# A change to a kernel

A Trainium2 kernel in raw Bass. Each change is traced through the code before it is run; then its result is given, and at the end why.

## The inputs

From the reference program:

~~~python
kernel_name = 'mk_xattn_ffn_d1_seqx_r2_6088c4'
~~~

The reference program's inputs, by name, type and shape:

~~~text
x: float32 [2, 2048, 512]
ctx_1024: float32 [2, 128, 512]
mask_Bx1xSxS2_fk0: float32 [2, 1, 2048, 128]
L0_xattn_wq_w: float32 [512, 512]
L0_xattn_wq_b: float32 [512]
L0_xattn_wk_w: float32 [512, 512]
L0_xattn_wk_b: float32 [512]
L0_xattn_wv_w: float32 [512, 512]
L0_xattn_wv_b: float32 [512]
L0_xattn_wo_w: float32 [512, 512]
L0_xattn_wo_b: float32 [512]
L0_ffn_w_freq_real: float32 [512, 512]
L0_ffn_w_freq_imag: float32 [512, 512]
L0_ffn_bias: float32 [512]
~~~

## The kernel

This version passes the check below. Parts that the changes do not touch are left out, as marked.

~~~python
from contextlib import ExitStack
import concourse.bass as bass
from concourse import mybir
ALU = mybir.AluOpType
ACT = mybir.ActivationFunctionType
AX = mybir.AxisListType
F32 = mybir.dt.float32
F32R = mybir.dt.float32r
F16 = mybir.dt.float16
D = 512
NB = 2
S = 2048
KEYS = 128
CH = 256
NC = NB * S // CH
NS = 4 * NC
V0, V1 = 2, NS + 16
NEG = 1e9
MASK_SCALE = 1e-9 / 32.0 ** 0.5 / 8.0
EPS = 1e-5
NX = 7
NM = 4
NT = 2
NZ = 3
NO = 8
SQ = 8.0
SO = 16.0
# ... lines 28 to 71 left out
def stats_slot(c, t):
    return 3 + t if c == 4 else 4 * (c - 4) + 2 + t
def small_slot(c):
    return 2 if c == 3 else 4 * (c - 3)
def hi_slot(c):
    return 3 if c == 3 else 5 if c == 4 else 4 * (c - 3)
def lo_slot(c):
    return 3 if c == 3 else 4 * (c - 3) + 2
def bo_slot(c):
    return c + 5 if c < 5 else 4 * (c - 3) + 3
def build(nc, x, xt, ctx_in, mask, wq, bq, wk, bk, wv, bv, wo, bo, lparts, tables, bf, eye, sums, pick, out):
    fills, front, slots = plan()
    at = {f: n for n, f in enumerate(fills)}
    with ExitStack() as stack:
        def sem(name):
            return stack.enter_context(nc.semaphore(name))
        base = 16512
        top = nc.sbuf_usable_end
        stack.enter_context(nc.sbuf_tensor("arena", [128, (top - base) // 4 - 16], F32))
        pos = [base]
        def sb(name, shape, dt, where=None):
            n = 2 if dt == F16 else 4
            for s in shape[1:]:
                n *= s
            n = (n + 31) // 32 * 32
            a = pos[0] if where is None else where
            if where is None:
                pos[0] += n
            assert a + n <= top, (name, a + n, top)
            return nc.alloc_sbuf_tensor_at(name, shape, dt, offset=a), a
        xs, _ = sb("xs", [128, NX, 2, D], F32)
        xtr, _ = sb("xtr", [128, NT, 4, CH], F32)
        xth, _ = sb("xth", [128, 2, 4, CH], F16)
        xtl, _ = sb("xtl", [128, 2, 4, CH], F16)
        srow, _ = sb("srow", [128, 2, CH], F16)
        wz, _ = sb("wz", [128, D], F16)
        stok, _ = sb("stok", [128, 2, 2, 128], F32)
        wqh, _ = sb("wqh", [128, 4, D], F16)
        wql, _ = sb("wql", [128, 4, D], F16)
        woh, _ = sb("woh", [128, 4, D], F16)
        wol, _ = sb("wol", [128, 4, D], F16)
        qh, _ = sb("qh", [128, 2, 4, CH], F16)
        ql, _ = sb("ql", [128, 2, 4, CH], F16)
        qs0, a_qs = sb("qs0", [128, 4, 4, CH], F16)
        qs1, _ = sb("qs1", [128, 4, 4, CH], F16)
        qs = [qs0, qs1]
        ks, _ = sb("ks", [128, 4, 4, NB, KEYS], F16)
        vs, _ = sb("vs", [128, NB, D], F32)
        ident, _ = sb("ident", [128, 128], F32)
        ms, _ = sb("ms", [128, NM, 2, KEYS], F32)
        zs, _ = sb("zs", [128, NZ, 2, 4, KEYS], F32)
        pt, a_pt = sb("pt", [128, 2, 4, CH], F32)
        rec, a_rec = sb("rec", [128, 2, CH], F32)
        rzb, _ = sb("rzb", [128, 2, 8, 32], F32)
# ... lines 126 to 128 left out
        x1, a_x1 = sb("x1", [128, NO, D], F32)
        x1nh, _ = sb("x1nh", [128, 2, D], F16)
        x1nl, _ = sb("x1nl", [128, 2, D], F16)
        x1h, _ = sb("x1h", [128, 2, 4, 128], F16)
        x1l, _ = sb("x1l", [128, 2, 4, 128], F16)
        mh, _ = sb("mh", [128, 4, D], F16)
        ml, _ = sb("ml", [128, 4, D], F16)
        assert pos[0] == a_x1 + 32768
        tb, _ = sb("tb", [128, 4, D // 2], F32)
        od, _ = sb("od", [128, 2, D // 2], F32)
        mf, _ = sb("mf", [128, D], F32)
        bob, _ = sb("bob", [128, D], F32)
        bfb, _ = sb("bfb", [128, D], F32)
        selh, _ = sb("selh", [128, 128], F16)
        selb, _ = sb("selb", [128, 128], F32)
        bkc, _ = sb("bkc", [128, 4], F32)
        half, _ = sb("half", [128, 2, 2], F32)
        st1, _ = sb("st1", [128, 2, 6], F32)
        ag1, _ = sb("ag1", [128, 2, 2, 2], F32)
        ve1, _ = sb("ve1", [128, 2], F32)
        rs1, _ = sb("rs1", [128, 4, 2], F32)
        h16, _ = sb("h16", [128, 2, 2], F16)
        st2, _ = sb("st2", [128, 2, 6], F32)
        ag2, _ = sb("ag2", [128, 2, 2], F32)
        ve2, _ = sb("ve2", [128, 2], F32)
        rs2, _ = sb("rs2", [128, NO], F32)
        stu, _ = sb("stu", [128, 6], F32)
        agu, _ = sb("agu", [128, 2], F32)
        nmin, _ = sb("nmin", [128, 4, 8], F32)
        nbias, _ = sb("nbias", [128, 4, 8], F32)
        zsum, _ = sb("zsum", [128, 4, 8], F32)
        rz, _ = sb("rz", [128, 4, 8], F32)
        us, a_us = sb("us", [128, 4, D], F32)
        wvs, a_wv = sb("wvs", [128, 4, D], F32)
        wks, _ = sb("wks", [128, 4, D], F32, a_pt)
        cxs, _ = sb("cxs", [128, NB, D], F32, a_ch)
        cxt, _ = sb("cxt", [128, 4, NB, KEYS], F32, a_cl)
        kbd, _ = sb("kbd", [128, 2, 4, 4, KEYS], F16, a_qs)
        bvb, _ = sb("bvb", [128, D], F32, a_cn)
        bqb, _ = sb("bqb", [128, D], F32, a_rec)
        kh, _ = sb("kh", [128, 4, NB, KEYS], F16)
        kl, _ = sb("kl", [128, 4, NB, KEYS], F16)
        lp, _ = sb("lp", [128, 16, 512], F32, a_x1)
        wqs, _ = sb("wqs", [128, 4, D], F32, a_us)
        wos, _ = sb("wos", [128, 4, D], F32, a_wv)
        bank = [stack.enter_context(nc.psum_tensor(f"bank{i}", [128, 512], F32)) for i in range(8)]
        A, PB, CX, G = bank[0:2], bank[2:4], bank[4], bank[5:8]
        d_x = [sem(f"d_x{i}") for i in range(NX)]
        d_m = [sem(f"d_m{i}") for i in range(NM)]
        d_q = [sem(f"d_q{i}") for i in range(2)]
        d_o = [sem(f"d_o{i}") for i in range(NO)]
        d_eye, d_cx, d_wv, d_wo, d_bb = (sem(f"d_{n}") for n in ("eye", "cx", "wv", "wo", "bb"))
# ... lines 181 to 183 left out
        d_ks, kb_hi, kb_lo, p_kz = sem("d_ks"), sem("kb_hi"), sem("kb_lo"), sem("p_kz")
        d_xt = [sem(f"d_xt{i}") for i in range(NT)]
        d_lp = [sem(f"d_lp{i}") for i in range(4)]
        d_t2 = [sem(f"d_t2{i}") for i in range(2)]
        g_done, sc_done, pt_done, pv_done = (sem(n) for n in ("g_done", "sc_done", "pt_done", "pv_done"))
        g_hi, ex_done, pt_copied, ch_done = (sem(n) for n in ("g_hi", "ex_done", "pt_copied", "ch_done"))
        w_hi, rc_done = sem("w_hi"), sem("rc_done")
        h1_done, h2_done, st_done, wz_hi = (sem(n) for n in ("h1_done", "h2_done", "st_done", "wz_hi"))
        g_free, tt_done, eq_done, mn_done = (sem(n) for n in ("g_free", "tt_done", "eq_done", "mn_done"))
        rz_done, cn_done, s1_done, a1_done, s2_done, a2_done, w_lo = (
            sem(n) for n in ("rz_done", "cn_done", "s1_done", "a1_done", "s2_done", "a2_done", "w_lo"))
        u_done, wz_lo, l0_done, m_hi, m_lo, b_zero, l2_done = (sem(n) for n in ("u_done", "wz_lo", "l0_done", "m_hi", "m_lo", "b_zero", "l2_done"))
        p_l1, p_l2, p_zero = (sem(n) for n in ("p_l1", "p_l2", "p_zero"))
        p_const, p_ms, p_nb, p_cl, p_st, p_xb, p_r2, p_x1b, p_sm, l_done, p_rz = (
            sem(n) for n in ("p_const", "p_ms", "p_nb", "p_cl", "p_st", "p_xb", "p_r2", "p_x1b", "p_sm", "l_done", "p_rz"))
        hi_count = {}
        for n, f in enumerate(fills):
            if f[0] in ("Q", "U", "M", "K", "W1"):
                hi_count[n] = len(hi_count) + 1
        def tile_of(c, t):
            return 2 * c + t
        x_d = x.rearrange("b (c t p) d -> p (b c) t d", t=2, p=128)
        m_d = mask.rearrange("b o (c t p) k -> p (b o c) t k", t=2, p=128)
        o_d = out.rearrange("b (n p) d -> p (b n) d", p=128)
        def w_view(w):
            return w.rearrange("(k p) n -> p k n", p=128)
        def stack_head(eng, c, j):
            for k, src in enumerate((qh, ql, qh)):
                eng.dma_start(qs[c % 2][32 * k:32 * k + 32, :, j, :],
                              src[32 * j:32 * j + 32, c % 2, :, :]).then_inc(d_q[c % 2], 16)
        def stack_k(eng, between):
            for k in range(3):
                if k == 2:
                    eng.wait_ge(g_free, at["K", 1] + 1)
                else:
                    eng.wait_ge(g_hi, hi_count[at["K", 1]])
                src = kl if k == 2 else kh
                for j in range(4):
                    eng.dma_start(ks[32 * k:32 * k + 32, :, j, :, :],
                                  src[32 * j:32 * j + 32, :, :, :]).then_inc(d_ks, 16)
                between[k]()
        def row(v):
            return v.rearrange("(o n) -> o n", o=1).broadcast_to([128, D])
        block = stack.enter_context(nc.Block())
        @block.sync
        def _(sp):
            def load_x(c):
                if c >= NX:
                    sp.wait_ge(g_free, at["WO", c - NX, 1] + 1)
                sp.dma_start(xs[:, c % NX], x_d[:, c]).then_inc(d_x[c % NX], 16)
            def load_xt(c):
                if c == NT:
                    sp.wait_ge(l0_done, 1)
                elif c > NT:
                    sp.wait_ge(p_l1, c - NT)
                sp.dma_start(xtr[:, c % NT], xt[:, c]).then_inc(d_xt[c % NT], 16)
            def load_mask(c):
                if c >= NM:
                    sp.wait_ge(tt_done, 2 * (4 * (c - NM) + 3) + 2)
                sp.dma_start(ms[:, c % NM], m_d[:, c]).then_inc(d_m[c % NM], 16)
            def stack_q(c):
                sp.wait_ge(g_free, at["Q", c, 3] + 1)
                if c >= 2:
                    sp.wait_ge(sc_done, 2 * (4 * (c - 2) + 3) + 2)
                for j in range(4):
                    stack_head(sp, c, j)
            def turn_x1n(c, t):
                n = tile_of(c, t)
                if c == NC - 1:
                    sp.wait_ge(l2_done, t + 1)
                else:
                    sp.wait_ge(p_l2, n + 1)
                if c >= 1:
                    sp.wait_ge(g_done, at["FF", c - 1, t] + 1)
                for src, dst in ((x1nh, x1h), (x1nl, x1l)):
                    sp.dma_start_transpose(dst[:, t], src[:, t]).then_inc(d_t2[t], 16)
            def store(c, t):
                n = tile_of(c, t)
                sp.wait_ge(g_free, at["FF", c, t] + 1)
                sp.dma_start(o_d[:, n], x1[:, n % NO, :]).then_inc(d_o[n % NO], 16)
            def load_parts(i):
                sp.dma_start(lp[:, 4 * i:4 * i + 4, :], lparts[:, 4 * i:4 * i + 4, :]).then_inc(d_lp[i], 16)
            def load_half(dst, w, i, done):
                n = slice(256 * i, 256 * i + 256)
                sp.dma_start(dst[:, :, n], w_view(w)[:, :, n]).then_inc(done[i], 16)
            load_half(wqs, wq, 0, d_wq)
            load_x(0)
            load_xt(0)
            sp.dma_start(ident[:], eye).then_inc(d_eye, 16)
            sp.dma_start(cxs[:], ctx_in.rearrange("b k d -> k b d")).then_inc(d_cx, 16)
            load_half(wks, wk, 0, d_wk)
            load_x(1)
# ... lines 276 to 281 left out
            load_xt(2)
            load_parts(1)
            load_x(3)
            sp.dma_start(wvs[:], w_view(wv)).then_inc(d_wv, 16)
            sp.dma_start(bvb[:], row(bv)).then_inc(d_bv, 16)
            load_mask(1)
            load_xt(3)
            stack_k(sp, (lambda: load_parts(2), lambda: load_parts(3),
                         lambda: sp.dma_start(tb[:], tables).then_inc(d_tb, 16)))
            load_x(4)
            stack_q(1)
            sp.dma_start(bob[:], row(bo)).then_inc(d_bb, 16)
            sp.dma_start(bfb[:], row(bf)).then_inc(d_bb, 16)
            load_mask(2)
            load_xt(4)
            for v in range(V0, V1):
                c, r = divmod(v, 4)
                if v == 3:
                    sp.wait_ge(g_done, at["V", 1] + 1)
                    sp.dma_start(wos[:], w_view(wo)).then_inc(d_wo, 16)
                if v == 5:
                    stack_q(2)
                if r == 0 and 0 <= c - 3 < NC:
                    turn_x1n(c - 3, 1)
                if r == 0 and 3 <= c + 2 < NC:
                    load_mask(c + 2)
                if r == 0 and 0 <= c - 4 < NC:
                    store(c - 4, 1)
                if r == 0 and 5 <= c + 4 < NC:
                    load_xt(c + 4)
                if r == 3 and 0 <= c - 2 < NC:
                    turn_x1n(c - 2, 0)
                if r == 3 and 5 <= c + 5 < NC:
                    load_x(c + 5)
                if r == 3 and 0 <= c - 3 < NC:
                    store(c - 3, 0)
                if r == 3 and 3 <= c + 2 < NC:
                    stack_q(c + 2)
            for i in range(NO):
                sp.wait_ge(d_o[i], 16 * len(range(i, 2 * NC, NO)))
        @block.tensor
        def _(pe):
            def split_mm(o, pairs):
                mm = []
                for (h, l), (m, n) in pairs:
                    mm += [(h, m), (h, n), (l, m)]
                for i, (a, b) in enumerate(mm):
                    last = pe.matmul(o, a, b, start=(i == 0), stop=(i == len(mm) - 1))
                return last
            def full_mm(o, pairs, first=True):
                for i, (a, b) in enumerate(pairs):
                    last = pe.matmul(o, a, b, start=(first and i == 0), stop=(i == len(pairs) - 1))
                return last
            def stat_rows(o, c):
                pe.wait_ge(p_st, c + 1)
                for t in range(2):
                    last = pe.transpose(o[:, 256 + 128 * t:384 + 128 * t], stok[:, c % 2, t], ident[:])
                return last
            def fill(n):
# ... lines 341 to 358 left out
                elif kind == "W1":
# ... lines 360 to 362 left out
                    pe.matmul(o[:, 0:256], selb[:], bqb[:, n1], start=True, stop=False)
                    pe.wait_ge(w_lo, c + 1)
                    last = full_mm(o[:, 0:256], [(selh[:], w[:, k, n1]) for w in (wqh, wql) for k in range(4)], False)
                elif kind == "ST":
                    last = stat_rows(o, c)
                elif kind == "V":
                    pe.wait_ge(d_wv, 16)
                    last = full_mm(o[:], [(cxt[:, k, c, :], wvs[:, k, :]) for k in range(4)])
                elif kind == "U":
                    pe.wait_ge(l_done, 6 if c < 2 else 12)
                    pe.wait_ge(d_tb, 16)
                    u, dt = divmod(c, 2)
                    for k in range(2):
                        pairs = []
                        for part in range(2):
                            lhs = lp[:, 4 * (2 * u + part), 256 * k + 128 * dt:256 * k + 128 * dt + 128]
# ... lines 379 to 385 left out
                elif kind == "Q":
                    pe.wait_ge(w_lo, f // 2 + 1)
                    if c == 0:
                        pe.wait_ge(l0_done, 1)
                    else:
                        pe.wait_ge(p_l1, c)
# ... lines 392 to 396 left out
                    for i, (a, b) in enumerate(mm):
                        pe.matmul(o[:, 0:256], a, b, start=(i == 0), stop=False)
                    pe.wait_ge(wz_lo, f // 2 + 1)
                    pe.wait_ge(st_done, c + 1)
                    last = pe.matmul(o[:, 0:256], wz[:, g], srow[:, c % 2], start=False, stop=True)
                    if f == 2 and 3 <= c + 1 < NC:
                        last = stat_rows(o, c + 1)
                elif kind == "WO":
                    pe.wait_ge(w_lo, 4)
                    pe.wait_ge(ch_done, 4 * c + 4)
                    pe.wait_ge(p_cl, 4 * c + 4)
                    g = slice(128 * f, 128 * f + 128)
                    last = split_mm(o[:], [((ch[:, c % 2, k, g], cl[:, c % 2, k, g]), (woh[:, k, :], wol[:, k, :]))
                                           for k in range(4)])
                elif kind == "FF":
                    pe.wait_ge(m_lo, 4)
                    pe.wait_ge(d_t2[f], 32 * (c + 1))
                    last = split_mm(o[:], [((x1h[:, f, k, :], x1l[:, f, k, :]), (mh[:, k, :], ml[:, k, :]))
                                           for k in range(4)])
                last.then_inc(g_done, 1)
            def scores(s, t):
                n = 2 * s + t
                c, g = divmod(s, 4)
                if n >= 2:
                    pe.wait_ge(tt_done, n - 1)
                if c == 0:
                    pe.wait_ge(kb_hi, 4 * (g // 2 + 1))
                    pe.wait_ge(kb_lo, 4 * (g // 2 + 1))
                    pe.wait_ge(g_free, at["Q", 0, g] + 1)
                    tok = slice(128 * t, 128 * t + 128)
                    for j in range(4):
                        last = full_mm(A[n % 2][:, 128 * j:128 * j + 128],
                                       [(qh[:, 0, g, tok], kbd[:, 0, g, j, :]), (ql[:, 0, g, tok], kbd[:, 0, g, j, :]),
                                        (qh[:, 0, g, tok], kbd[:, 1, g, j, :])])
                    last.then_inc(sc_done, 1)
                    return
                if s == 4:
                    pe.wait_ge(d_ks, 12 * 16)
                if g == 0:
                    pe.wait_ge(d_q[c % 2], 12 * 16 * ((c + 1) // 2))
                for j in range(4):
                    last = pe.matmul(A[n % 2][:, 128 * j:128 * j + 128], qs[c % 2][0:96, g, j, 128 * t:128 * t + 128],
                                     ks[0:96, g, j, c // (NC // NB), :], start=True, stop=True)
                last.then_inc(sc_done, 1)
# ... lines 441 to 467 left out
            def zeros(count):
                for i in range(count):
                    pe.matmul(CX[:, 0:256], qh[:, 1, 0, 0:128], qh[:, 1, 1, :], start=True, stop=True)
# ... lines 471 to 484 left out
        def _(act):
            def stat_copy(src, c):
                if c == 0:
                    act.wait_ge(p_zero, 3)
                return act.copy(srow[0:64, c % 2], src[0:64, 256:512])
            def hi(n):
                kind, c, *rest = fills[n]
                if kind == "ST":
                    act.wait_ge(g_done, n + 1)
                    stat_copy(G[n % 3], c).then_inc(st_done, 1)
                if n not in hi_count:
                    return
                f = rest[0] if rest else 0
                src = G[n % 3]
                act.wait_ge(g_done, n + 1)
                if kind in ("U", "M"):
                    if c >= 2 or kind == "M":
                        act.wait_ge(g_free, (at[kind, c - 2] if c >= 2 else at["U", c + 2]) + 1)
                    last = act.copy(od[:, c % 2], src[:, 256:512])
                elif kind == "K":
                    if c == 0:
                        act.wait_ge(d_b, 16)
                    for i in range(2):
                        g = 2 * c + i
                        last = act.activation(kh[:, g].rearrange("p b k -> p (b k)"), src[:, 256 * i:256 * i + 256],
                                              ACT.Identity, bias=bkc[:, g:g + 1])
                elif kind == "W1":
                    last = act.copy(wz[:, 256 * c:256 * c + 256], src[:, 0:256])
                elif kind == "Q":
                    if f == 2 and 3 <= c + 1 < NC:
                        stat_copy(src, c + 1).then_inc(st_done, 1)
                    if f == 0 and c == 2:
                        act.wait_ge(sc_done, 8)
                    if f == 0 and c >= 3:
                        act.wait_ge(d_q[c % 2], 12 * 16 * ((c - 1) // 2))
                    last = act.copy(qh[:, c % 2, f, :], src[:, 0:256])
                last.then_inc(g_hi, 1)
            def high_m(c):
                act.wait_ge(g_free, at["M", c] + 1)
                act.activation(mh[:, c, :], mf[:], ACT.Identity, scale=SO / D).then_inc(m_hi, 1)
            def split_hi(c):
                act.wait_ge(d_xt[c % NT], 16 * (c // NT + 1))
                if c >= 2:
                    act.wait_ge(g_done, at["Q", c - 2, 3] + 1)
                act.copy(xth[:, c % 2], xtr[:, c % NT]).then_inc(h1_done, 1)
            def norm_hi2(c, t):
                n = tile_of(c, t)
                act.wait_ge(g_free, at["WO", c, t] + 1)
                if c >= 1:
                    act.wait_ge(d_t2[t], 32 * c)
                act.copy(x1nh[:, t], x1[:, n % NO, :]).then_inc(h2_done, 1)
            def exps(s, t):
                if t == 0:
                    act.wait_ge(p_nb, s + 1)
                for j in range(4):
                    z = zs[:, s % NZ, t, j, :]
                    i = 4 * t + j
                    last = act.activation(z, z, ACT.Exp, bias=nbias[:, s % 4, i:i + 1], scale=-NEG,
                                          accum_out=zsum[:, s % 4, i:i + 1])
                if t == 1:
                    last.then_inc(ex_done, 1)
            def copy_pt(s, f):
                act.wait_ge(pt_done, 2 * s + f + 1)
                if f == 0 and s >= 2:
                    act.wait_ge(pv_done, s - 1)
                act.copy(pt[:, s % 2, 2 * f:2 * f + 2, :], PB[f][:]).then_inc(pt_copied, 1)
            def copy_rec(s):
                act.wait_ge(pv_done, s + 1)
                act.copy(rec[:, s % 2, :], CX[:, 256:512]).then_inc(rc_done, 1)
            def ctx_hi(s):
                c, g = divmod(s, 4)
                act.wait_ge(cn_done, s + 1)
                if g == 0 and c >= 2:
                    act.wait_ge(g_done, at["WO", c - 2, 1] + 1)
                act.copy(ch[:, c % 2, g, :], cn[:, s % 2, :]).then_inc(ch_done, 1)
            act.dma_start(bkc[:], bk).then_inc(d_b, 16)
            act.dma_start(selh[:], sums).then_inc(d_sel, 16)
            act.dma_start(selb[:], pick).then_inc(d_sel, 16)
            act.wait_ge(b_zero, 1)
            act.dma_start(bqb[0:1, :], bq.rearrange("(o n) -> o n", o=1)).then_inc(d_sel, 16)
            def high_q(i):
                n = slice(256 * i, 256 * i + 256)
                act.wait_ge(d_wq[i], 16)
                act.activation(wqh[:, :, n], wqs[:, :, n], ACT.Identity, scale=SQ).then_inc(w_hi, 1)
            high_q(0)
            split_hi(0)
            hi(at["W1", 0])
            high_q(1)
            hi(at["K", 0])
            hi(at["ST", 0])
            hi(at["Q", 0, 0])
            hi(at["Q", 0, 1])
            split_hi(1)
            hi(at["W1", 1])
            hi(at["Q", 0, 2])
            exps(0, 0)
            hi(at["K", 1])
# ... lines 582 to 588 left out
            exps(1, 1)
            hi(at["Q", 1, 2])
            hi(at["Q", 1, 3])
            for v in range(V0, V1):
                c, r = divmod(v, 4)
                held, mids = slots[v][1:]
                if v == 5:
                    act.wait_ge(d_wo, 16)
                    act.activation(woh[:], wos[:], ACT.Identity, scale=SO).then_inc(w_hi, 1)
                if 0 <= v - 4 < NS:
                    copy_rec(v - 4)
                if 2 <= v - 1 < NS:
                    exps(v - 1, 0)
                if 0 <= v - 2 < NS:
                    copy_pt(v - 2, 0)
                    copy_pt(v - 2, 1)
                if 2 <= v - 1 < NS:
                    exps(v - 1, 1)
                if 0 <= v - 4 < NS:
                    ctx_hi(v - 4)
                if 0 <= v - 9 < 4:
                    high_m(v - 9)
                for n in held + mids:
# ... lines 612 to 620 left out
        def _(dve):
            def lo(n):
                kind, c, *rest = fills[n]
                f = rest[0] if rest else 0
                src = G[n % 3]
                if n in hi_count:
                    dve.wait_ge(g_hi, hi_count[n])
                elif kind == "ST":
                    dve.wait_ge(st_done, c + 1)
                else:
                    dve.wait_ge(g_done, n + 1)
                if kind == "CT":
                    last = dve.tensor_copy(cxt[:, :, c], src[:].rearrange("p (k n) -> p k n", k=4))
                elif kind == "V":
                    dve.wait_ge(d_bv, 16)
                    last = dve.tensor_tensor(vs[:, c, :], src[:], bvb[:], ALU.add)
                elif kind == "U":
                    dve.bn_stats(stu[:], src[:, 0:256]).then_inc(u_done, 1)
                    dve.wait_ge(u_done, 2 * c + 1)
                    dve.bn_aggr(agu[:], stu[:]).then_inc(u_done, 1)
                    dve.wait_ge(u_done, 2 * c + 2)
                    for i, o in enumerate((ALU.add, ALU.subtract)):
                        last = dve.scalar_tensor_tensor(out=us[:, c, 256 * i:256 * i + 256], in0=src[:, 0:256],
                                                        scalar=agu[:, 0:1], in1=od[:, c % 2], op0=ALU.subtract, op1=o)
                elif kind == "M":
                    if c >= 1:
                        dve.wait_ge(m_lo, c)
                    for i, o in enumerate((ALU.add, ALU.subtract)):
                        last = dve.tensor_tensor(mf[:, 256 * i:256 * i + 256], src[:, 0:256], od[:, c % 2], o)
                elif kind == "K":
                    for i in range(2):
                        g = 2 * c + i
                        last = dve.scalar_tensor_tensor(
                            out=kl[:, g].rearrange("p b k -> p (b k)"), in0=src[:, 256 * i:256 * i + 256],
                            scalar=bkc[:, g:g + 1], in1=kh[:, g].rearrange("p b k -> p (b k)"),
                            op0=ALU.add, op1=ALU.subtract)
                elif kind == "W1":
                    z = wz[32:64, 256 * c:256 * c + 256]
                    dve.tensor_tensor(z, src[32:64, 0:256], z, ALU.subtract).then_inc(wz_lo, 1)
                    dve.wait_ge(wz_lo, c + 1)
                    dve.engine_nop().then_inc(g_free, 1)
                    return
                elif kind == "ST":
                    dve.engine_nop().then_inc(g_free, 1)
                    return
                elif kind == "Q":
                    last = dve.tensor_tensor(ql[:, c % 2, f, :], src[:, 0:256], qh[:, c % 2, f, :], ALU.subtract)
                elif kind == "WO":
                    n1 = tile_of(c, f)
                    dve.wait_ge(p_xb, n1 + 1)
                    if n1 >= NO:
                        dve.wait_ge(d_o[n1 % NO], 16 * (n1 // NO))
                    last = dve.scalar_tensor_tensor(out=x1[:, n1 % NO, :], in0=src[:], scalar=1.0 / SO,
                                                    in1=xs[:, c % NX, f, :], op0=ALU.mult, op1=ALU.add)
                elif kind == "FF":
                    n1 = tile_of(c, f)
                    dve.wait_ge(p_x1b, n1 + 1)
                    last = dve.scalar_tensor_tensor(out=x1[:, n1 % NO, :], in0=src[:], scalar=rs2[:, n1 % NO:n1 % NO + 1],
                                                    in1=x1[:, n1 % NO, :], op0=ALU.mult, op1=ALU.add)
                last.then_inc(g_free, 1)
            def low_m(c):
                dve.wait_ge(m_hi, c + 1)
                dve.scalar_tensor_tensor(out=ml[:, c, :], in0=mf[:], scalar=SO / D, in1=mh[:, c, :],
                                         op0=ALU.mult, op1=ALU.subtract).then_inc(m_lo, 1)
            def mask_mul(s, t):
                n = 2 * s + t
                c = s // 4
                dve.wait_ge(sc_done, n + 1)
                dve.wait_ge(p_ms, c + 1)
                if t == 0 and s >= NZ:
                    dve.wait_ge(pt_done, 2 * (s - NZ) + 2)
                dve.tensor_tensor(zs[:, s % NZ, t], A[n % 2][:].rearrange("p (h k) -> p h k", h=4),
                                  ms[:, c % NM, t, :].unsqueeze(1).broadcast_to([128, 4, KEYS]),
                                  ALU.mult).then_inc(tt_done, 1)
            def zero_to_neg(s):
                z = zs[:, s % NZ].rearrange("p t h k -> p (t h k)")
                dve.wait_ge(tt_done, 2 * s + 2)
                dve.scalar_tensor_tensor(out=z, in0=z, scalar=0.0, in1=z, op0=ALU.is_equal,
                                         op1=ALU.subtract).then_inc(eq_done, 1)
            def least(s):
                dve.wait_ge(eq_done, s + 1)
                dve.tensor_reduce(nmin[:, s % 4, :], zs[:, s % NZ].rearrange("p t h k -> p (t h) k"),
                                  AX.X, ALU.min).then_inc(mn_done, 1)
            def recip(s):
                dve.wait_ge(ex_done, s + 1)
                dve.reciprocal(rz[:, s % 4, :], zsum[:, s % 4, :]).then_inc(rz_done, 1)
            def ctx_norm(s):
                dve.wait_ge(rc_done, s + 1)
                if s >= 2:
                    dve.wait_ge(p_cl, s - 1)
                dve.tensor_tensor(cn[:, s % 2, :], CX[:, 0:256], rec[:, s % 2, :], ALU.mult).then_inc(cn_done, 1)
            def split_lo0():
                dve.wait_ge(h1_done, 1)
                dve.tensor_tensor(xtl[:, 0], xtr[:, 0], xth[:, 0], ALU.subtract).then_inc(l0_done, 1)
            def stats1(c, t):
                n = tile_of(c, t)
                if t == 0:
                    dve.wait_ge(d_x[c % NX], 16 * (c // NX + 1))
                    if c >= 2:
                        dve.wait_ge(p_st, c - 1)
                if n >= 2:
                    dve.wait_ge(a1_done, n - 1)
                dve.bn_stats(st1[:, t, :], xs[:, c % NX, t, :]).then_inc(s1_done, 1)
            def mean1(c, t):
                n = tile_of(c, t)
                dve.wait_ge(s1_done, n + 1)
                dve.bn_aggr(ag1[:, c % 2, t, :], st1[:, t, :]).then_inc(a1_done, 1)
            def fold(n):
                q, i = divmod(n, 3)
                o1, o2 = ((ALU.add, ALU.add), (ALU.subtract, ALU.add),
                          (ALU.add, ALU.subtract), (ALU.subtract, ALU.subtract))[q]
                a, b, o = ((0, 1, o1), (2, 3, o1), (0, 2, o2))[i]
                if i == 0:
                    dve.wait_ge(d_lp[q], 16)
                if i == 2:
                    dve.wait_ge(l_done, n)
                a, b = 4 * q + a, 4 * q + b
                dve.tensor_tensor(lp[:, a, :], lp[:, a, :], lp[:, b, :], o).then_inc(l_done, 1)
            def last_lo2(t):
                n = tile_of(NC - 1, t)
                dve.wait_ge(h2_done, n + 1)
                dve.tensor_tensor(x1nl[:, t], x1[:, n % NO, :], x1nh[:, t], ALU.subtract).then_inc(l2_done, 1)
            def moments(c):
                for stats in (stats1, mean1):
                    for t in range(2):
                        stats(c, t)
            def spread_k(h):
                dve.wait_ge(p_kz, 1)
                dve.wait_ge(g_free, at["K", h] + 1)
                for j in range(4):
                    q = slice(32 * j, 32 * j + 32)
                    dve.tensor_copy(kbd[q, 1, 2 * h:2 * h + 2, j, :], kl[q, 2 * h:2 * h + 2, 0, :]).then_inc(kb_lo, 1)
            def stats2(c, t):
                n = tile_of(c, t)
                dve.wait_ge(g_free, at["WO", c, t] + 1)
                if n >= 2:
                    dve.wait_ge(p_r2, n - 1)
                dve.bn_stats(st2[:, t, :], x1[:, n % NO, :]).then_inc(s2_done, 1)
            def mean2(c, t):
                n = tile_of(c, t)
                dve.wait_ge(s2_done, n + 1)
                dve.bn_aggr(ag2[:, t, :], st2[:, t, :]).then_inc(a2_done, 1)
            def low_q(i):
                n = slice(256 * i, 256 * i + 256)
                dve.wait_ge(w_hi, i + 1)
                dve.scalar_tensor_tensor(out=wql[:, :, n], in0=wqs[:, :, n], scalar=SQ, in1=wqh[:, :, n],
                                         op0=ALU.mult, op1=ALU.subtract).then_inc(w_lo, 1)
            dve.memset(bqb[:], 0.0).then_inc(b_zero, 1)
            low_q(0)
            moments(0)
            lo(at["W1", 0])
            lo(at["CT", 0])
            lo(at["CT", 1])
            split_lo0()
            low_q(1)
            moments(1)
            lo(at["K", 0])
            spread_k(0)
            lo(at["ST", 0])
            lo(at["Q", 0, 0])
            lo(at["Q", 0, 1])
            mask_mul(0, 0)
            mask_mul(0, 1)
            lo(at["W1", 1])
            zero_to_neg(0)
            least(0)
            lo(at["Q", 0, 2])
            moments(2)
# ... lines 789 to 795 left out
            lo(at["ST", 1])
            moments(3)
            lo(at["Q", 1, 0])
            lo(at["Q", 1, 1])
            lo(at["Q", 1, 2])
            lo(at["Q", 1, 3])
            for n in range(3):
                fold(n)
            for v in range(V0, V1):
                c, r = divmod(v, 4)
                held, mids = slots[v][1:]
                if 0 <= v < NS:
                    mask_mul(v, 0)
                    mask_mul(v, 1)
# ... lines 810 to 827 left out
                if 0 <= v - 2 < NS:
                    recip(v - 2)
                for _, mean, *ct in tasks:
                    mean(*ct)
                if c - 2 == NC - 1 and r < 2:
                    last_lo2(r)
                if v in (2, 3, 4):
                    for n in range(3 * v - 3, 3 * v):
                        fold(n)
                if v in (6, 7):
                    k = slice(2 * (v - 6), 2 * (v - 6) + 2)
                    dve.wait_ge(w_hi, 3)
                    dve.scalar_tensor_tensor(out=wol[:, k], in0=wos[:, k], scalar=SO, in1=woh[:, k],
                                             op0=ALU.mult, op1=ALU.subtract).then_inc(w_lo, 1)
        @block.gpsimd
        def _(pool):
            small = [0]
            def step(ins):
                small[0] += 1
                ins.then_inc(p_sm, 1)
                pool.wait_ge(p_sm, small[0])
            def stat_cols(c):
                pool.wait_ge(a1_done, 2 * c + 2)
                a = ag1[:, c % 2]
                step(pool.tensor_scalar(ve1[:], a[:, :, 1], EPS, None, ALU.add))
                if c >= 4:
                    pool.wait_ge(p_ms, c - 3)
                pool.tensor_tensor(rs1[:, c % 4], ve1[:], half[:, 0], ALU.pow)
                step(pool.tensor_tensor(a[:, :, 1], ve1[:], half[:, 1], ALU.pow))
                step(pool.tensor_copy(h16[:], a))
                if c >= 2:
                    pool.wait_ge(st_done, c - 1)
                z = stok[:, c % 2, :, 0:64].rearrange("p t (u w) -> p t u w", u=2)[:, :, :, 0:2]
                step(pool.tensor_copy(z, h16[:].unsqueeze(2).broadcast_to([128, 2, 2, 2])))
                pool.tensor_tensor(stok[:, c % 2, :, 2:4], a, h16[:], ALU.subtract).then_inc(p_st, 1)
            def split_lo(c):
                pool.wait_ge(h1_done, c + 1)
                pool.tensor_tensor(xtl[:, c % 2], xtr[:, c % NT], xth[:, c % 2], ALU.subtract).then_inc(p_l1, 1)
            def add_bo(c, t):
                if c == 0 and t == 0:
                    pool.wait_ge(d_bb, 2 * 16)
                pool.wait_ge(a1_done, 2 * c + t + 1)
                z = xs[:, c % NX, t, :]
                pool.tensor_tensor(z, z, bob[:], ALU.add).then_inc(p_xb, 1)
            def rstd2(c, t):
                n = tile_of(c, t)
                pool.wait_ge(a2_done, n + 1)
                step(pool.tensor_scalar(ve2[:, t:t + 1], ag2[:, t, 1:2], EPS, SO * SO, ALU.add, ALU.mult))
                if n >= NO:
                    pool.wait_ge(g_free, at["FF", (n - NO) // 2, t] + 1)
                pool.tensor_tensor(rs2[:, n % NO:n % NO + 1], ve2[:, t:t + 1], half[:, 0, 0:1], ALU.pow).then_inc(p_r2, 1)
            def norm_lo2(c, t):
                n = tile_of(c, t)
                pool.wait_ge(h2_done, n + 1)
                pool.tensor_tensor(x1nl[:, t], x1[:, n % NO, :], x1nh[:, t], ALU.subtract).then_inc(p_l2, 1)
# ... lines 883 to 892 left out
            def scale_mask(c):
                pool.wait_ge(d_m[c % NM], 16 * (c // NM + 1))
                pool.wait_ge(p_st, c + 1)
                for t in range(2):
                    z = ms[:, c % NM, t]
                    last = pool.tensor_scalar(z, z, rs1[:, c % 4, t:t + 1], MASK_SCALE, ALU.mult, ALU.mult)
                last.then_inc(p_ms, 1)
            def bias(s):
                pool.wait_ge(mn_done, s + 1)
                if s >= 4:
                    pool.wait_ge(ex_done, s - 3)
                pool.tensor_scalar(nbias[:, s % 4, :], nmin[:, s % 4, :], NEG, None, ALU.mult).then_inc(p_nb, 1)
            def spread(s):
                pool.wait_ge(rz_done, s + 1)
                if s >= 2:
                    pool.wait_ge(pv_done, s - 1)
                pool.tensor_copy(rzb[:, s % 2], rz[:, s % 4, :].unsqueeze(2).broadcast_to([128, 8, 32])).then_inc(p_rz, 1)
            def ctx_lo(s):
                c, g = divmod(s, 4)
                pool.wait_ge(ch_done, s + 1)
                pool.tensor_tensor(cl[:, c % 2, g, :], cn[:, s % 2, :], ch[:, c % 2, g, :],
                                   ALU.subtract).then_inc(p_cl, 1)
            def spread_k(h):
                pool.wait_ge(g_hi, hi_count[at["K", h]])
                for j in range(4):
                    q = slice(32 * j, 32 * j + 32)
                    pool.tensor_copy(kbd[q, 0, 2 * h:2 * h + 2, j, :],
                                     kh[q, 2 * h:2 * h + 2, 0, :]).then_inc(kb_hi, 1)
                    pool.wait_ge(kb_hi, 4 * h + j + 1)
# ... lines 922 to 930 left out
            stat_cols(0)
            scale_mask(0)
            pool.wait_ge(p_ms, 1)
            spread_k(0)
            stat_cols(1)
            split_lo(1)
            bias(0)
            spread_k(1)
            bias(1)
            scale_mask(1)
            stat_cols(2)
            split_lo(2)
            for v in range(V0, V1):
                c, r = divmod(v, 4)
                if 0 <= v - 3 < NS:
                    spread(v - 3)
                for a in range(5, NC):
                    if small_slot(a) == v:
                        stat_cols(a)
# ... lines 950 to 970 left out
                        add_bo(a, 1)
                if r == 0 and 2 <= c + 1 < NC:
                    scale_mask(c + 1)
                for a in range(3, NC):
                    if lo_slot(a) == v:
                        split_lo(a)
def frequencies():
    import numpy as np
    return np.concatenate([np.arange(0, D // 2, 2), np.arange(1, D // 2, 2)])
def host_layout(wr, wi):
    import numpy as np
    n = D // 2
    k = frequencies()
    p, q = k, (D - k) % D
    z = np.zeros((n, n), wr.dtype)
    def four(m):
        return [m[np.ix_(p, p)].copy(), m[np.ix_(q, p)].copy(), m[np.ix_(p, q)].copy(), m[np.ix_(q, q)].copy()]
# ... lines 988 to 1001 left out
def select_rows():
    import numpy as np
    sums, pick = np.zeros((128, 128), np.float16), np.zeros((128, 128), np.float32)
    sums[:, [0, 2, 32]] = -1.0
    pick[0, [1, 3, 33]] = SQ
    return sums, pick
def dft_tables():
    import numpy as np
    n = D // 2
    kj = np.outer(frequencies(), np.arange(n)) % D
    c, s = np.cos(2 * np.pi * kj / D), np.sin(2 * np.pi * kj / D)
    c[0] = 0.5
    s[0] = 1.0 - 2.0 * (np.arange(n) % 2)
    t = np.concatenate([c, s]).astype(np.float32).reshape(4, 128, n).transpose(1, 0, 2)
    return np.ascontiguousarray(t)
def kernel(x, ctx_1024, mask_Bx1xSxS2_fk0, L0_xattn_wq_w, L0_xattn_wq_b, L0_xattn_wk_w, L0_xattn_wk_b,
# ... lines 1018 to 1033 left out
    args = [nc.dram_tensor(n, a.shape, mybir.dt.from_np(a.dtype), kind="ExternalInput").ap()
            for n, a in arrays.items()]
    args.append(nc.dram_tensor("out_0", (NB, S, D), F32, kind="ExternalOutput").ap())
# ... lines 1037 to 1040 left out
~~~

## The check

Each version is built for the chip and then run in the instruction-level simulator with its race detector on. The run must end, and the outputs must be finite and agree with the reference within bounds. A version can fail by a data race, a semaphore race, a deadlock, NaN or inf, wrong values, a read of memory that it has not written, or a refusal by the build. The simulator fills memory that was never written with NaN and refuses most reads of bytes that still belong to an earlier tile. The race detector takes semaphore waits and drains, with what follows from them, as order. Queue order serves between TensorE's matmuls and transposes, except in the row-tile case below; on another engine it does not order a compute instruction's write after an earlier compute instruction's read, whatever the distance. It also counts as data races, when nothing orders them, two engines on one PSUM bank and 32-partition quadrant, reads included; two matmuls from different row tiles of one tiling mode into one bank and quadrant; and two Pool instructions in which different Q7 cores both read or both write the same 16 partitions, the cores being counted from each operand's start partition. A wait on an engine's compute instruction covers its earlier compute instructions. Most reads of SBUF or PSUM bytes last written under another tensor's name are refused, padding included.

## Change 1, to the kernel above

~~~diff
--- before.py
+++ after.py
@@ -101,8 +101,8 @@
             return nc.alloc_sbuf_tensor_at(name, shape, dt, offset=a), a
         xs, _ = sb("xs", [128, NX, 2, D], F32)
         xtr, _ = sb("xtr", [128, NT, 4, CH], F32)
-        xth, _ = sb("xth", [128, 2, 4, CH], F16)
-        xtl, _ = sb("xtl", [128, 2, 4, CH], F16)
+        xth, a_xth = sb("xth", [128, 2, 4, CH], F16)
+        xtl, a_xtl = sb("xtl", [128, 2, 4, CH], F16)
         srow, _ = sb("srow", [128, 2, CH], F16)
         wz, _ = sb("wz", [128, D], F16)
         stok, _ = sb("stok", [128, 2, 2, 128], F32)
@@ -160,6 +160,8 @@
         rz, _ = sb("rz", [128, 4, 8], F32)
         us, a_us = sb("us", [128, 4, D], F32)
         wvs, a_wv = sb("wvs", [128, 4, D], F32)
+        lasth, _ = sb("lasth", [128, 2, 4, 128], F16, a_xth)
+        lastl, _ = sb("lastl", [128, 2, 4, 128], F16, a_xtl)
         wks, _ = sb("wks", [128, 4, D], F32, a_pt)
         cxs, _ = sb("cxs", [128, NB, D], F32, a_ch)
         cxt, _ = sb("cxt", [128, 4, NB, KEYS], F32, a_cl)
@@ -170,7 +172,7 @@
         kl, _ = sb("kl", [128, 4, NB, KEYS], F16)
         lp, _ = sb("lp", [128, 16, 512], F32, a_x1)
         wqs, _ = sb("wqs", [128, 4, D], F32, a_us)
-        wos, _ = sb("wos", [128, 4, D], F32, a_wv)
+        wos, _ = sb("wos", [128, 4, D], F32, a_us)
         bank = [stack.enter_context(nc.psum_tensor(f"bank{i}", [128, 512], F32)) for i in range(8)]
         A, PB, CX, G = bank[0:2], bank[2:4], bank[4], bank[5:8]
         d_x = [sem(f"d_x{i}") for i in range(NX)]
@@ -187,12 +189,12 @@
         d_t2 = [sem(f"d_t2{i}") for i in range(2)]
         g_done, sc_done, pt_done, pv_done = (sem(n) for n in ("g_done", "sc_done", "pt_done", "pv_done"))
         g_hi, ex_done, pt_copied, ch_done = (sem(n) for n in ("g_hi", "ex_done", "pt_copied", "ch_done"))
-        w_hi, rc_done = sem("w_hi"), sem("rc_done")
+        w_hi, w_sc, rc_done = sem("w_hi"), sem("w_sc"), sem("rc_done")
         h1_done, h2_done, st_done, wz_hi = (sem(n) for n in ("h1_done", "h2_done", "st_done", "wz_hi"))
         g_free, tt_done, eq_done, mn_done = (sem(n) for n in ("g_free", "tt_done", "eq_done", "mn_done"))
         rz_done, cn_done, s1_done, a1_done, s2_done, a2_done, w_lo = (
             sem(n) for n in ("rz_done", "cn_done", "s1_done", "a1_done", "s2_done", "a2_done", "w_lo"))
-        u_done, wz_lo, l0_done, m_hi, m_lo, b_zero, l2_done = (sem(n) for n in ("u_done", "wz_lo", "l0_done", "m_hi", "m_lo", "b_zero", "l2_done"))
+        u_done, wz_lo, l0_done, m_hi, m_lo, b_zero, l2_done, l_hi, o_lo = (sem(n) for n in ("u_done", "wz_lo", "l0_done", "m_hi", "m_lo", "b_zero", "l2_done", "l_hi", "o_lo"))
         p_l1, p_l2, p_zero = (sem(n) for n in ("p_l1", "p_l2", "p_zero"))
         p_const, p_ms, p_nb, p_cl, p_st, p_xb, p_r2, p_x1b, p_sm, l_done, p_rz = (
             sem(n) for n in ("p_const", "p_ms", "p_nb", "p_cl", "p_st", "p_xb", "p_r2", "p_x1b", "p_sm", "l_done", "p_rz"))
@@ -250,9 +252,13 @@
             def turn_x1n(c, t):
                 n = tile_of(c, t)
                 if c == NC - 1:
+                    sp.wait_ge(g_done, at["Q", c, 3] + 1)
+                    sp.wait_ge(h2_done, n + 1)
+                    sp.dma_start_transpose(lasth[:, t], x1nh[:, t]).then_inc(d_t2[t], 16)
                     sp.wait_ge(l2_done, t + 1)
-                else:
-                    sp.wait_ge(p_l2, n + 1)
+                    sp.dma_start_transpose(lastl[:, t], x1nl[:, t]).then_inc(d_t2[t], 16)
+                    return
+                sp.wait_ge(p_l2, n + 1)
                 if c >= 1:
                     sp.wait_ge(g_done, at["FF", c - 1, t] + 1)
                 for src, dst in ((x1nh, x1h), (x1nl, x1l)):
@@ -285,6 +291,8 @@
             sp.dma_start(wvs[:], w_view(wv)).then_inc(d_wv, 16)
             sp.dma_start(bvb[:], row(bv)).then_inc(d_bv, 16)
             load_mask(1)
+            sp.wait_ge(w_lo, 2)
+            sp.dma_start(wos[:], w_view(wo)).then_inc(d_wo, 16)
             load_xt(3)
             stack_k(sp, (lambda: load_parts(2), lambda: load_parts(3),
                          lambda: sp.dma_start(tb[:], tables).then_inc(d_tb, 16)))
@@ -296,12 +304,9 @@
             load_xt(4)
             for v in range(V0, V1):
                 c, r = divmod(v, 4)
-                if v == 3:
-                    sp.wait_ge(g_done, at["V", 1] + 1)
-                    sp.dma_start(wos[:], w_view(wo)).then_inc(d_wo, 16)
                 if v == 5:
                     stack_q(2)
-                if r == 0 and 0 <= c - 3 < NC:
+                if r == 0 and 0 <= c - 3 < NC - 1:
                     turn_x1n(c - 3, 1)
                 if r == 0 and 3 <= c + 2 < NC:
                     load_mask(c + 2)
@@ -309,8 +314,10 @@
                     store(c - 4, 1)
                 if r == 0 and 5 <= c + 4 < NC:
                     load_xt(c + 4)
-                if r == 3 and 0 <= c - 2 < NC:
+                if r == 3 and 0 <= c - 2 < NC - 1:
                     turn_x1n(c - 2, 0)
+                if r in (1, 2) and c - 2 == NC - 1:
+                    turn_x1n(c - 2, r - 1)
                 if r == 3 and 5 <= c + 5 < NC:
                     load_x(c + 5)
                 if r == 3 and 0 <= c - 3 < NC:
@@ -369,7 +376,7 @@
                     pe.wait_ge(d_wv, 16)
                     last = full_mm(o[:], [(cxt[:, k, c, :], wvs[:, k, :]) for k in range(4)])
                 elif kind == "U":
-                    pe.wait_ge(l_done, 6 if c < 2 else 12)
+                    pe.wait_ge(l_done if c < 2 else l_hi, 6)
                     pe.wait_ge(d_tb, 16)
                     u, dt = divmod(c, 2)
                     for k in range(2):
@@ -402,7 +409,7 @@
                     if f == 2 and 3 <= c + 1 < NC:
                         last = stat_rows(o, c + 1)
                 elif kind == "WO":
-                    pe.wait_ge(w_lo, 4)
+                    pe.wait_ge(o_lo, 2)
                     pe.wait_ge(ch_done, 4 * c + 4)
                     pe.wait_ge(p_cl, 4 * c + 4)
                     g = slice(128 * f, 128 * f + 128)
@@ -411,7 +418,8 @@
                 elif kind == "FF":
                     pe.wait_ge(m_lo, 4)
                     pe.wait_ge(d_t2[f], 32 * (c + 1))
-                    last = split_mm(o[:], [((x1h[:, f, k, :], x1l[:, f, k, :]), (mh[:, k, :], ml[:, k, :]))
+                    h, l = (lasth, lastl) if c == NC - 1 else (x1h, x1l)
+                    last = split_mm(o[:], [((h[:, f, k, :], l[:, f, k, :]), (mh[:, k, :], ml[:, k, :]))
                                            for k in range(4)])
                 last.then_inc(g_done, 1)
             def scores(s, t):
@@ -569,9 +577,9 @@
             high_q(0)
             split_hi(0)
             hi(at["W1", 0])
-            high_q(1)
             hi(at["K", 0])
             hi(at["ST", 0])
+            high_q(1)
             hi(at["Q", 0, 0])
             hi(at["Q", 0, 1])
             split_hi(1)
@@ -592,9 +600,6 @@
             for v in range(V0, V1):
                 c, r = divmod(v, 4)
                 held, mids = slots[v][1:]
-                if v == 5:
-                    act.wait_ge(d_wo, 16)
-                    act.activation(woh[:], wos[:], ACT.Identity, scale=SO).then_inc(w_hi, 1)
                 if 0 <= v - 4 < NS:
                     copy_rec(v - 4)
                 if 2 <= v - 1 < NS:
@@ -602,6 +607,11 @@
                 if 0 <= v - 2 < NS:
                     copy_pt(v - 2, 0)
                     copy_pt(v - 2, 1)
+                if v == 2:
+                    act.wait_ge(d_wo, 16)
+                    act.activation(wos[:], wos[:], ACT.Identity, scale=SO).then_inc(w_sc, 1)
+                    act.wait_ge(w_sc, 1)
+                    act.copy(woh[:], wos[:]).then_inc(w_hi, 1)
                 if 2 <= v - 1 < NS:
                     exps(v - 1, 1)
                 if 0 <= v - 4 < NS:
@@ -635,6 +645,7 @@
                     dve.wait_ge(d_bv, 16)
                     last = dve.tensor_tensor(vs[:, c, :], src[:], bvb[:], ALU.add)
                 elif kind == "U":
+                    dve.wait_ge(o_lo, 2)
                     dve.bn_stats(stu[:], src[:, 0:256]).then_inc(u_done, 1)
                     dve.wait_ge(u_done, 2 * c + 1)
                     dve.bn_aggr(agu[:], stu[:]).then_inc(u_done, 1)
@@ -733,9 +744,9 @@
                 if i == 0:
                     dve.wait_ge(d_lp[q], 16)
                 if i == 2:
-                    dve.wait_ge(l_done, n)
+                    dve.wait_ge(l_hi, n - 6)
                 a, b = 4 * q + a, 4 * q + b
-                dve.tensor_tensor(lp[:, a, :], lp[:, a, :], lp[:, b, :], o).then_inc(l_done, 1)
+                dve.tensor_tensor(lp[:, a, :], lp[:, a, :], lp[:, b, :], o).then_inc(l_hi, 1)
             def last_lo2(t):
                 n = tile_of(NC - 1, t)
                 dve.wait_ge(h2_done, n + 1)
@@ -772,13 +783,13 @@
             lo(at["CT", 0])
             lo(at["CT", 1])
             split_lo0()
-            low_q(1)
             moments(1)
             lo(at["K", 0])
             spread_k(0)
             lo(at["ST", 0])
             lo(at["Q", 0, 0])
             lo(at["Q", 0, 1])
+            low_q(1)
             mask_mul(0, 0)
             mask_mul(0, 1)
             lo(at["W1", 1])
@@ -799,8 +810,6 @@
             lo(at["Q", 1, 1])
             lo(at["Q", 1, 2])
             lo(at["Q", 1, 3])
-            for n in range(3):
-                fold(n)
             for v in range(V0, V1):
                 c, r = divmod(v, 4)
                 held, mids = slots[v][1:]
@@ -831,14 +840,9 @@
                     mean(*ct)
                 if c - 2 == NC - 1 and r < 2:
                     last_lo2(r)
-                if v in (2, 3, 4):
+                if v in (3, 4):
                     for n in range(3 * v - 3, 3 * v):
                         fold(n)
-                if v in (6, 7):
-                    k = slice(2 * (v - 6), 2 * (v - 6) + 2)
-                    dve.wait_ge(w_hi, 3)
-                    dve.scalar_tensor_tensor(out=wol[:, k], in0=wos[:, k], scalar=SO, in1=woh[:, k],
-                                             op0=ALU.mult, op1=ALU.subtract).then_inc(w_lo, 1)
         @block.gpsimd
         def _(pool):
             small = [0]
@@ -912,6 +916,26 @@
                 pool.wait_ge(ch_done, s + 1)
                 pool.tensor_tensor(cl[:, c % 2, g, :], cn[:, s % 2, :], ch[:, c % 2, g, :],
                                    ALU.subtract).then_inc(p_cl, 1)
+            def fold(n):
+                q, i = divmod(n, 3)
+                o1, o2 = ((ALU.add, ALU.add), (ALU.subtract, ALU.add),
+                          (ALU.add, ALU.subtract), (ALU.subtract, ALU.subtract))[q]
+                a, b, o = ((0, 1, o1), (2, 3, o1), (0, 2, o2))[i]
+                if i == 0:
+                    pool.wait_ge(d_lp[q], 16)
+                if i == 2:
+                    pool.wait_ge(l_done, n)
+                a, b = 4 * q + a, 4 * q + b
+                pool.tensor_tensor(lp[:, a, :], lp[:, a, :], lp[:, b, :], o).then_inc(l_done, 1)
+            def last_lo2(t):
+                n = tile_of(NC - 1, t)
+                pool.wait_ge(h2_done, n + 1)
+                pool.tensor_tensor(x1nl[:, t], x1[:, n % NO, :], x1nh[:, t], ALU.subtract).then_inc(l2_done, 1)
+            def low_o():
+                pool.wait_ge(w_hi, 3)
+                for i in range(2):
+                    k = slice(2 * i, 2 * i + 2)
+                    pool.tensor_tensor(wol[:, k], wos[:, k], woh[:, k], ALU.subtract).then_inc(o_lo, 1)
             def spread_k(h):
                 pool.wait_ge(g_hi, hi_count[at["K", h]])
                 for j in range(4):
@@ -934,12 +958,19 @@
             spread_k(0)
             stat_cols(1)
             split_lo(1)
+            fold(0)
+            fold(1)
             bias(0)
+            fold(2)
+            fold(3)
+            pool.wait_ge(l_done, 4)
             spread_k(1)
             bias(1)
             scale_mask(1)
             stat_cols(2)
             split_lo(2)
+            fold(4)
+            fold(5)
             for v in range(V0, V1):
                 c, r = divmod(v, 4)
                 if 0 <= v - 3 < NS:
@@ -974,6 +1005,8 @@
                 for a in range(3, NC):
                     if lo_slot(a) == v:
                         split_lo(a)
+                if v == 3:
+                    low_o()
 def frequencies():
     import numpy as np
     return np.concatenate([np.arange(0, D // 2, 2), np.arange(1, D // 2, 2)])
~~~

### Trace

1. Hunks in order.
 - `lasth`/`lastl` [128,2,4,128] F16 are placed at `a_xth`/`a_xtl`.
 - `wos` moves from `a_wv` to `a_us`.
 - New semaphores: `w_sc`, `l_hi`, `o_lo`.
 - `turn_x1n` for chunk NC-1 writes `lasth`/`lastl`, and its SP slots change.
 - The `wos` DMA moves before `load_xt(3)`, behind `w_lo >= 2`.
 - PE: U waits on `l_done` or `l_hi` at 6; WO waits `o_lo >= 2`; FF picks `lasth`/`lastl` for the last chunk.
 - ACT: `high_q(1)` is later; `woh` is made at v=2 through an in-place scaling of `wos`.
 - DVE: U waits `o_lo`; folds 6 to 11 signal `l_hi`; `low_q(1)` is later; the `wol` work is gone.
 - Pool: folds 0 to 5, `low_o` at v=3, and an uncalled `last_lo2`.

2. Alias `lasth`. `xth` is 2·4·256·2 = 4096 bytes; `lasth` is 2·4·128·2 = 2048 bytes, exactly `xth[:, 0]`. NC = 2·2048/256 = 16, so slot 0 was last used by chunk 14. Is its last reader finished? SP waits `g_done` at `at["Q", 15, 3] + 1`. PE finishes matmuls in program order, so chunk 14's Q fills are done. Pool's `split_lo(14)` read of `xth[:, 0]` is covered, because Q waits `p_l1`. The same holds for `xtl`. No split writes slot 0 after chunk 14. Each transpose writes all of `lasth[:, t]`, so FF reads bytes written under that name. Closed.

3. Last-turn counts. Turn (14,0) is at v=67 and (14,1) at v=68 (c=17, c-3=14 < 15). Turn (15,0) is at v=69 and (15,1) at v=70; c=18 is now excluded. Each turn still gives 32 on `d_t2[t]`, so FF(15,t) finds 32·16 = 512. `x1nh` is ready by `h2_done >= n+1`, `x1nl` by `l2_done >= t+1`. Does anything increment `l2_done` twice? Pool's `last_lo2` has no printed call; DVE calls its own at v=68 and 69. ACT's `norm_hi2(15,t)` waits 32·15, which turn 14 supplies earlier on SP. Both transposes are on SP, one stream. The missing wait on FF(14,t) is not needed, since `x1h`/`x1l` are not written.

4. SP blocking at v=69. It needs `norm_hi2(15,0)`, hence WO(15,0), which on DVE needs tile 22's store on `d_o[6]`, issued by `store(11,0)` at v=59. DVE itself needs `h2_done 31` at v=68. No later SP item is required first.

5. `wos` over `wqs`. Readers of `wqs` are `high_q` (ACT) and `low_q` (DVE). The DMA waits `w_lo >= 2`; `low_q(i)` waited `w_hi >= i+1`, so ACT's reads are covered too. Ordered.

6. `us` over `wos`. ACT scales in place with `w_sc`, waits for it, then copies to `woh` with `w_hi` reaching 3. `low_o` waits `w_hi >= 3`, reads `wos` twice and brings `o_lo` to 2. DVE's U waits `o_lo >= 2` before writing `us`. Scaling by 16 is exact, so `wol` has the value it had. WO's wait on `o_lo` covers `woh` transitively. `w_lo` now stops at 2, and printed waits ask for at most `f // 2 + 1` = 2 or, in W1, `c + 1` = 2.

7. Removed wait `g_done at["V", 1]` on SP. It guarded `wvs` against `wos`; `wvs` now has no later tenant. The later `stack_q(2)` over `kbd` has its own wait, `sc_done >= 8`, all chunk 0 scores.

8. Startup cycle through `w_lo >= 2`? SP stops after `load_mask(1)`. `low_q(1)` follows Q(0,1) on DVE; Q(0,0) and Q(0,1) need `w_lo >= 1`, `xt` 0 and statistics of chunk 0, all loaded before. `high_q(1)` follows `hi(ST,0)`. W1(1) and Q(0,2), which need `w_lo >= 2`, come after on DVE and ACT alike. The load behind `d_wq[1]` is in left-out SP lines ahead of the wait. No cycle appears.

9. Fold counts. Pool: fold(2) waits `l_done >= 2`, fold(5) waits 5; six increments total. DVE: fold(8) waits `l_hi >= 2`, fold(11) waits 5; six total. U with c<2 uses u=0, thus q 0 and 1, the Pool folds; c≥2 uses q 2 and 3, the DVE folds. Each semaphore has one writer. fold(3) needs `d_lp[1]`, issued after `load_xt(2)`, which needs only `l0_done`.

10. Q7 core rule. The Trainium skill's GPSIMD page says consecutive Pool instructions are no barrier between cores. `spread_k(1)` starts at partitions 32j, while the folds start at 0. `pool.wait_ge(l_done, 4)` comes directly before it and covers folds 0 to 3 and the earlier `bias(0)`. `spread_k` ends on `kb_hi`, so `bias(1)` and fold(4) follow a wait. `low_o` and its neighbours `split_lo` and `spread` all start at partition 0. All operands are SBUF, legal for Pool.

11. `x1` over `lp`. Folds' reads of rows 1, 3, 5, 7 now sit on Pool. x1 writes come after WO's `g_done`, which follows the U fills on PE, which waited `l_done 6` and `l_hi 6`. This takes U before WO in fill order; the `us` to M to `mh` chain already needs U before FF and `plan` is left out. Step 6's style of transitive order covers these reads just as it covers U's own reads.

12. Deadlock through U's new wait? DVE blocks at U(0) until Pool ends v=3. The former folds 3 to 5 at the end of DVE's v=2 put lo(U,0) at v≥3. Pool's v=3 has `spread(0)` (`rz_done 1`, DVE v=2) and `split_lo(3)` (`h1_done`, ACT), plus left-out lines, where `bias` may need `least(3)`. If U(0) sat in DVE's v=3 before `least(3)`, this could lock. The slots (`plan`) and DVE lines 810-827 are left out, so this stays open, without printed evidence of a cycle.

13. `high_m`, `rs2` and the stores are untouched. ACT's v=2 wait on `d_wo` is met by a DMA issued before `stack_k`, needing nothing from ACT's v=2.

14. Weighing: every printed alias and count closes. The riskiest new access is DVE's write of `us` over `wos`, closed by `dve.wait_ge(o_lo, 2)`; its only residual risk is the unseen slot of U(0). The forecast is a pass, with deadlock as the alternative.

Verdict before the run: it passes the check (chance of passing: 77 in 100).

### Result

The version passed the check. It also gave the right result on a Trainium2 chip.

## Why change 1 passed

A near version failed with a data race:

~~~text
RaceCondition: Serialization hazard (transpose DMA then transpose DMA): the earlier instruction completes at semaphore $145 >= 480 and engine Activation has only waited for $145 >= 448 when the current instruction issues; two descriptor streams (different issuing engines or SWDGE queues) may have crossbar transposes in flight at the same time. On trn2 both complete with status ok while whole source rows can land in the wrong columns of both destinations. Make that engine wait for the value the earlier instruction completes at, its full completion count: a smaller count, or waiting only until the earlier instruction has issued, is not enough.
Earlier instruction:
[cut]
~~~

From that version to this one:

~~~diff
--- before.py
+++ after.py
@@ -253,6 +253,8 @@
                 n = tile_of(c, t)
                 if c == NC - 1:
+                    sp.wait_ge(g_done, at["Q", c, 3] + 1)
+                    sp.wait_ge(h2_done, n + 1)
+                    sp.dma_start_transpose(lasth[:, t], x1nh[:, t]).then_inc(d_t2[t], 16)
                     sp.wait_ge(l2_done, t + 1)
-                    sp.wait_ge(g_done, at["Q", c, 3] + 1)
                     sp.dma_start_transpose(lastl[:, t], x1nl[:, t]).then_inc(d_t2[t], 16)
                     return
@@ -540,8 +542,4 @@
                     act.wait_ge(d_t2[t], 32 * c)
                 act.copy(x1nh[:, t], x1[:, n % NO, :]).then_inc(h2_done, 1)
-                if c == NC - 1:
-                    act.wait_ge(h2_done, n + 1)
-                    act.wait_ge(g_done, at["Q", c, 3] + 1)
-                    act.dma_start_transpose(lasth[:, t], x1nh[:, t]).then_inc(d_t2[t], 16)
             def exps(s, t):
                 if t == 0:
~~~

The easiest place to break is the last chunk, where each tile's two transposes now have separate waits and go to `lasth` and `lastl`. The message gives the deciding rule, and the Trainium skill's DMA page agrees: crossbar transposes on different streams must not be in flight together, and the later engine must wait for the earlier one's full count.

In the near version ACT issued the `lasth` transpose in `norm_hi2`, while SP issued all the others. Before tile (15,0), ACT waits `d_t2[0]` for 32·15 = 480. For `d_t2[1]` its last wait is the one of `norm_hi2(14, 1)`, 32·14 = 448. The pair is likely `turn_x1n(14, 1)` on SP, whose second transpose brings `d_t2[1]` to 480, and ACT's transpose for (15,0).

Here `sp.dma_start_transpose(lasth[:, t], x1nh[:, t])` puts every printed transpose on SP, one stream. The move keeps the data order too: `h2_done >= n+1` covers `x1nh`. `g_done` at `at["Q", c, 3] + 1` covers the last reads of `xth` and `xtl`, whose slot 0 the new names share. `l2_done` covers `x1nl`. Each tile still adds 32, so FF finds 32·16 = 512.

The version passed the simulator and gave the right result on the chip.

The trace in hindsight. The forecast was right. Step 3 decided it, with both last-chunk transposes on SP as one stream; step 2 closed the `xth`/`xtl` alias. The result settles the open doubt of step 12: Pool's v=3 and DVE's new `o_lo` wait do not lock. That step and step 11's order of U before WO rested on the left-out `plan`; step 8 also leaned on left-out SP lines for the second half of `wq`.

To carry over. When a change moves or splits crossbar transposes, check which engine issues each one. If two engines do, check that waits order the later behind the full completion of every transpose the earlier stream has issued, not just of those that raise the semaphore of its own tile.
